# A change to a kernel

A Trainium2 kernel in raw Bass. Each change is traced through the code before it is run; then its result is given, and at the end why.

## The inputs

The reference program's inputs, by name, type and shape:

~~~text
x: float32 [8, 64, 256]
ctx_1024: float32 [8, 1024, 256]
mask_BxSxS2_ik1: int32 [8, 64, 1024]
L0_xattn_w_q: float32 [256, 256]
L0_xattn_w_k: float32 [256, 256]
L0_xattn_w_v: float32 [256, 256]
L0_xattn_w_o: float32 [256, 256]
L0_xattn_b_q: float32 [256]
L0_xattn_b_k: float32 [256]
L0_xattn_b_v: float32 [256]
L0_xattn_b_o: float32 [256]
L0_attn_log_dt: float32 [256, 1]
L0_attn_inv_w_real: float32 [256, 16]
L0_attn_w_imaginary: float32 [256, 16]
L0_attn_B: float32 [256, 16, 2]
L0_attn_P: float32 [1, 256, 16, 2]
L0_attn_C: float32 [256, 16, 2]
L0_attn_D: float32 [256]
L0_ffn_keys: float32 [16, 256]
L0_ffn_w1: float32 [16, 1024, 256]
L0_ffn_b1: float32 [16, 1024]
L0_ffn_w2: float32 [16, 256, 1024]
L0_ffn_b2: float32 [16, 256]
L0_ffn_rw: float32 [16, 256]
L0_ffn_rb: float32 [16]
L1_xattn_gamma: float32 [256]
L1_xattn_beta: float32 [256]
L1_attn_W_in: float32 [1024, 256]
L1_attn_W_out: float32 [256, 512]
L1_attn_W_sB: float32 [16, 512]
L1_attn_W_sC: float32 [16, 512]
L1_attn_W_sD1: float32 [128, 512]
L1_attn_W_sD2: float32 [512, 128]
L1_attn_conv_w: float32 [512, 1, 4]
L1_attn_conv_b: float32 [512]
L1_attn_A_param: float32 [512, 16]
L1_attn_D_param: float32 [512]
L1_ffn_gate_w: float32 [8, 256]
L1_ffn_wg: float32 [8, 128, 256]
L1_ffn_wu: float32 [8, 128, 256]
L1_ffn_wd: float32 [8, 256, 128]
L1_ffn_sg: float32 [128, 256]
L1_ffn_su: float32 [128, 256]
L1_ffn_sd: float32 [256, 128]
~~~

## The kernel

This version passes the check below. Parts that the changes do not touch are left out, as marked.

~~~python
from contextlib import ExitStack
import concourse.bass as bass
import numpy as np
from concourse import mybir
F32 = mybir.dt.float32
F32R = mybir.dt.float32r
I32 = mybir.dt.int32
ACT = mybir.ActivationFunctionType
ALU = mybir.AluOpType
AX = mybir.AxisListType
P = 128
B, S, D = 8, 64, 256
KEYS = 1024
TOK = B * S
TC = TOK // P
# ... lines 16 to 19 left out
PAIRS, PAIR_W = HPC // 2, 2 * DH
EPS = 1e-5
NSTATE, MODES = 16, 5
E0, TOP0, F0 = 16, 4, 1024
FC = F0 // P
# ... lines 25 to 27 left out
CC = DI // P
NEG = -9000000000000000.0
EW = 2 * DC * F0
UNITS = FC
# ... lines 32 to 37 stand in the diff
FB = 3
LAYERS = 6
Q_BANKS, FIRST_BANKS = (2, 3, 5, 6), (4, 7)
KEYS_AT, VALUES_AT, NEXT_KEYS_AT = (0, 2), (1, 3, 5, 7), (4, 6)
EARLY = 2
UNITS1 = CC * GROUPS
HELD_BANKS, Y_BANK, GATE_BANK, B_BANKS, C_BANK = (0, 2), 2, 3, (6, 3), 7
EARLY_IN = 1
X_BANKS, X1_BANKS = (6, 7), (4, 5)
UP_BANKS, DOWN_BANKS, TURN_BANK = (0, 1, 7), (4, 5), 6
STACKS = D // 64
STAGE_AT, PHASE_AT, PLAN_END = 51 * 1024, 83 * 1024, 207 * 1024
def columns(widths):
    at, out = 0, {}
    for name, width in widths:
        out[name] = (at, at + width)
        at += width
    return out, at
FIRST, FIRST_W = columns([("wq", DC * 2 * D), ("bq", STACKS), ("wk", DC * D), ("bk", DC), ("wv", DC * D)])
# ... lines 57 to 60 left out
LATER, LATER_W = columns([
    ("wo", DC * D), ("log_dt", DC), ("inv_w", DC * NSTATE), ("w_im", DC * NSTATE), ("B", DC * NSTATE * 2),
    ("P", DC * NSTATE * 2), ("C", DC * NSTATE * 2), ("D", DC), ("keys", DC * E0), ("rw", DC * E0),
    ("b1", E0 * FC), ("w_in", DC * 2 * DI), ("w_sbc", CC * 2 * NSTATE), ("w_sd1", CC * DISCR), ("w_sd2", DI),
# ... lines 65 to 78 left out
    def step(self, ins):
        self.mark(ins)
        self.settle()
# ... lines 82 to 86 left out
def build(nc, d, out):
    ctx = ExitStack()
    with ctx:
        names = set()
        def sem(name):
            assert name not in names
            names.add(name)
            return ctx.enter_context(nc.semaphore(name))
        base = -(-nc.sbuf_base // 64) * 64
        place = {"common": base, "stage": base + STAGE_AT, "phase": base + PHASE_AT}
        ends = {"common": place["stage"], "stage": place["phase"], "phase": base + PLAN_END}
        def sb(region, name, shape, dt=F32):
            width = int(np.prod(shape[1:])) * 4
            at = place[region]
            place[region] = at + -(-width // 64) * 64
            assert place[region] <= ends[region], (name, region, place[region] - ends[region])
            return nc.alloc_sbuf_tensor_at(name, shape, dt, offset=at)
# ... lines 104 to 108 left out
        X = sb("common", "X", [P, TC, D])
# ... lines 110 to 115 left out
        taps = sb("common", "taps", [P, B, DC])
        key_sum = sb("common", "key_sum", [P, DC, E0])
        key_sq = sb("common", "key_sq", [P, DC, E0])
        stat2 = sb("common", "stat2", [P, TC, 4])
# ... lines 120 to 125 stand in the diff
        for k in range(2):
            ctx_hi.append(sb("stage", f"ctx_hi{k}", [P, DC, KEYS], F32R))
            ctx_lo.append(sb("stage", f"ctx_lo{k}", [P, DC, KEYS], F32R))
        top = place["phase"]
        ctx_raw = sb("phase", "ctx_raw", [P, DC, KEYS])
        w_kv = [[sb("phase", f"w_{n}_{part_of}", [P, DC, D], F32R) for part_of in ("hi", "lo")] for n in "kv"]
        k_stack = sb("phase", "k_stack", [P, STACKS, KEYS], F32R)
        V = sb("phase", "V", [P, KC, D])
        probs = [sb("phase", f"probs{k}", [P, KEYS]) for k in range(2)]
        probsT = [sb("phase", f"probsT{k}", [P, KC, PAIRS, P]) for k in range(DC)]
        q_part = [sb("phase", f"q_{n}", [P, STACKS, TOK], F32R) for n in ("hi", "lo")]
        q_stack = [sb("phase", f"q_stack_{n}", [P, STACKS, 4, S], F32R) for n in ("hi", "lo")]
        negmax_raw = [sb("phase", f"negmax_raw{k}", [P, 1]) for k in range(2)]
        negmax = [sb("phase", f"negmax{k}", [P, 1]) for k in range(2)]
        sums = [sb("phase", f"sums{k}", [P, PAIRS]) for k in range(DC)]
        inv_sums = [sb("phase", f"inv_sums{k}", [P, PAIRS]) for k in range(DC)]
        inv_diag = sb("phase", "inv_diag", [P, PAIRS, P])
        own = sb("phase", "own", [P, 2, S])
        attn = sb("phase", "attn", [P, DC, P])
        s4 = {n: sb("phase", "s4_" + n, [P, DC * NSTATE]) for n in ("wr", "wi", "ew")}
        s4v = sb("phase", "s4_v", [P, 7, DC * NSTATE])
        s4t = sb("phase", "s4_t", [P, DC * NSTATE])
        s4g = [sb("phase", f"s4_g{k}", [P, MODES, DC * NSTATE]) for k in range(6)]
        s4p = sb("phase", "s4_p", [P, 8, MODES * DC, NSTATE])
        s4s = sb("phase", "s4_s", [P, 14, MODES, DC])
        s4dt = sb("phase", "s4_dt", [P, DC])
# ... lines 152 to 160 stand in the diff
        sumsq = sb("phase", "sumsq", [P, TC])
        rank = sb("phase", "rank", [P, TC, E0])
        best = sb("phase", "best", [P, TC])
# ... lines 164 to 170 stand in the diff
        shift = sb("phase", "shift", [P, E0])
        shifted = sb("phase", "shifted", [P, TC, E0])
        slot = sb("phase", "slot", [P, TC, E0])
# ... lines 174 to 184 stand in the diff
        above = sb("phase", "above", [P, TC, E0, E0])
        tied = sb("phase", "tied", [P, TC, E0, E0])
        squares = sb("phase", "squares", [P, TC, D])
        place["common"], common_end = base, place["common"]
        zero = sb("common", "zero", [P, TILES * D // 8])
# ... lines 190 to 195 left out
        slots = sb("common", "slots", [P, TC * TOP0], I32)
        owner = sb("common", "owner", [1, OVER], I32)
        gate_top = sb("common", "gate_top", [P, TC, TOP0])
        assert place["common"] <= base + FIRST_W * 4
        place["common"] = common_end
        x_slots = nc.dram_tensor("x_slots", (TILES * P, D), F32, kind="Internal").ap()
        y_slots = nc.dram_tensor("y_slots", (TILES * P, D), F32, kind="Internal").ap()
        place["phase"] = top
        place["stage"] = base + STAGE_AT
        mask = [sb("phase", f"mask{k}", [P, KEYS], I32) for k in range(2)]
        ctxT2, ctxN2 = [], []
        for p in range(TC):
            ctxT2.append(sb("phase" if p else "stage", f"ctxT2{p}", [P, 2, DC, KEYS]))
            ctxN2.append(sb("phase" if p else "stage", f"ctxN2{p}", [P, 2, KC, D]))
        probs2 = [sb("phase", f"probs2{k}", [P, KEYS]) for k in range(2)]
        probsT2 = sb("phase", "probsT2", [P, KC, P])
        mask += [sb("phase", f"mask{p}", [P, KEYS], I32) for p in range(2, TC)]
        place["phase"] = top
        place["stage"] = base + STAGE_AT
        Bbc = sb("phase", "Bbc", [P, NSTATE, TOK])
        Cbc = sb("phase", "Cbc", [P, NSTATE, TOK])
        a_pad = sb("phase", "a_pad", [P, CC, B, S + KER - 1])
        aT = sb("phase", "aT", [P, CC, TOK])
        gT = sb("phase", "gT", [P, CC, TOK])
        delta = sb("phase", "delta", [P, CC, TOK])
        drive = sb("phase", "drive", [P, CC, TOK])
        conv_acc = sb("phase", "conv_acc", [P, CC, TOK])
        gated_sum = sb("phase", "gated_sum", [P, TOK])
        bc = sb("stage", "bc", [4 * NSTATE, TOK], F32R)
        two_hot = sb("stage", "two_hot", [4 * NSTATE, 2 * NSTATE], F32R)
        lowT = sb("stage", "lowT", [P, TOK])
        acc = lowT
        inject = [sb("stage", f"inject{k}", [P, GS, TOK]) for k in range(2)]
        shown = [sb("stage", f"shown{k}", [P, GS, TOK]) for k in range(2)]
        wf = [sb("phase", f"wf{k}", [P, 3 * D]) for k in range(FB)]
        place["phase"] = top
        f_hi = [sb("phase", f"f_hi{k}", [P, 3 * D], F32R) for k in range(FB)]
        f_lo = [sb("phase", f"f_lo{k}", [P, 3 * D], F32R) for k in range(FB)]
        x1_hi = sb("phase", "x1_hi", [P, DC, TOK], F32R)
        x1_lo = sb("phase", "x1_lo", [P, DC, TOK], F32R)
        act_f = [sb("phase", f"act_f{k}", [P, TOK]) for k in range(FB)]
        hid_f = [sb("phase", f"hid_f{k}", [P, TOK]) for k in range(FB)]
        hid_hi = [sb("phase", f"hid_hi{k}", [P, TOK], F32R) for k in range(FB)]
        hid_lo = [sb("phase", f"hid_lo{k}", [P, TOK], F32R) for k in range(FB)]
        logits1 = sb("phase", "logits1", [P, TC, ROUTED1])
        above1 = sb("phase", "above1", [P, TC, ROUTED1, ROUTED1])
        tied1 = sb("phase", "tied1", [P, TC, ROUTED1, ROUTED1])
        rank1 = sb("phase", "rank1", [P, TC, ROUTED1])
        best1 = sb("phase", "best1", [P, TC])
        gate1 = sb("phase", "gate1", [P, TC, E1])
        banks = ctx.enter_context(nc.psum_tensor("banks", [P, 8, 512], F32))
        def pb(i):
            return banks[:, i, :] if isinstance(i, int) else banks[:, bass.ds(i, 1), :].rearrange("p a n -> p (a n)")
        def two(i):
            return banks[:, 2 * i:2 * i + 2, :].rearrange("p a n -> p (a n)")
        loaded = {n: sem("loaded_" + n) for n in ("x", "first", "table", "later", "rows", "b2")}
        ctx_loaded = sem("ctx_loaded")
        raw_loaded = [sem(f"raw_loaded{k}") for k in range(WB)]
        stored = sem("stored")
        dve_step, pool_step = sem("dve_step"), sem("pool_step")
# ... lines 256 to 259 left out
        q_done, q_hi_ready, q_lo_ready, heads_ready = sem("q_done"), sem("q_hi_ready"), sem("q_lo_ready"), sem("heads_ready")
        w_hi_ready, w_lo_ready, ctx_hi_ready, ctx_lo_ready = (
            sem(n) for n in ("w_hi_ready", "w_lo_ready", "ctx_hi_ready", "ctx_lo_ready"))
# ... lines 263 to 275 left out
        rows_loaded = [sem(f"rows_loaded{k}") for k in range(len(X_PIECES) - 1)]
        y_stored = [sem(f"y_stored{k}") for k in range(YB)]
        gathered = [sem(f"gathered{t}") for t in range(TC)]
# ... lines 279 to 284 stand in the diff
        maskneg_ready, scores2_done, max2_ready, exp2_done = (
            sem(n) for n in ("maskneg_ready", "scores2_done", "max2_ready", "exp2_done"))
        turned2, left2_ready, right2_ready, mixed_done = (sem(n) for n in ("turned2", "left2_ready", "right2_ready", "mixed_done"))
# ... lines 288 to 310 left out
        def raw_loads(k):
            return 16 * len(range(k, TILES, WB))
        def y_stores(k):
            return 16 * len(range(k, TILES, YB))
        def norm_of(k, t):
            return TC * (k - 1) + t + 1
        def piece_at(b, step, last=False):
            return 8 * b + (3 + step - sum(last and step > at for at in NEXT_KEYS_AT))
        block = ctx.enter_context(nc.Block())
        @block.sync
        def _(sp):
            sp.dma_start(X[:], d["x"].rearrange("(c p) n -> p c n", p=P)).then_inc(loaded["x"], 16)
            sp.dma_start(table[:], d["table"]).then_inc(loaded["table"], 16)
            sp.dma_start(first[:], d["first"]).then_inc(loaded["first"], 16)
            sp.dma_start(ctx_raw[:], d["ctxT"][0]).then_inc(ctx_loaded, 16)
            sp.dma_start(rows[:], d["rows"]).then_inc(loaded["rows"], 16)
            sp.dma_start(later[:], d["later"]).then_inc(loaded["later"], 16)
            sp.dma_start(b2[:], d["b2"]).then_inc(loaded["b2"], 16)
            with sp.Fori(0, B - 1) as n:
                sp.wait_ge(ctx_lo_ready, DC * n + DC)
                sp.dma_start(ctx_raw[:], d["ctxT"][bass.ds(n + 1, 1)].rearrange("a p c n -> p (a c) n")).then_inc(ctx_loaded, 16)
            def expert(i):
                if i < E0:
                    of = d["w0"][i]
                else:
                    if i == E0:
                        sp.wait_ge(slots_ready, 2)
                    e = sp.value_load(owner[0:1, i - E0:i - E0 + 1], min_val=0, max_val=E0 - 1)
                    of = d["w0"][bass.ds(e, 1)].rearrange("a p n -> p (a n)")
                sp.dma_start(raw[i % WB][:], of).then_inc(raw_loaded[i % WB], 16)
            def context(p):
                sp.dma_start(ctxT2[p][:], d["ctxT"][2 * p:2 * p + 2].rearrange("b p c n -> p b c n"))\
                    .then_inc(ctxT2_loaded[p], 16)
                sp.dma_start(ctxN2[p][:], d["ctxN"][2 * p:2 * p + 2].rearrange("b p k n -> p b k n"))\
                    .then_inc(ctxN2_loaded[p], 16)
            for k, pieces in enumerate((piece_at(B - 2, VALUES_AT[-1]), 8 * B)):
                sp.wait_ge(proj_done, pieces)
                expert(k + 1)
            sp.wait_ge(x_updated, 1)
            sp.wait_ge(pads_ready, 1)
            sp.dma_start(x_slots.rearrange("(p a) n -> p (a n)", p=P).rearrange("p (k n) -> p k n", k=8), over(zero[:], 8, 1))\
                .then_inc(zeroed, 16)
            sp.wait_ge(taps_ready, 1)
# ... lines 354 to 361 stand in the diff
            for i in range(TILES):
                sp.wait_ge(down_done, UNITS * (i + 1))
                if i + WB < TILES:
                    expert(i + WB)
                if i == TILES - 4:
                    context(0)
                if i == TILES - 2:
# ... lines 369 to 374 stand in the diff
            sp.wait_ge(x_updated, 4)
            for k in range(FB):
                sp.dma_start(wf[k][:], d["w1"][k]).then_inc(wf_loaded[k], 16)
            with sp.Fori(0, E1 // FB - 1) as n:
                for k in range(FB):
                    sp.wait_ge(f_lo_ready, FB * n + (k + 1))
                    sp.dma_start(wf[k][:], d["w1"][bass.ds(FB * n + (FB + k), 1)].rearrange("a p n -> p (a n)"))\
                        .then_inc(wf_loaded[k], 16)
            sp.wait_ge(x_updated, LAYERS)
            sp.dma_start(out.rearrange("(c p) n -> p c n", p=P), X[:]).then_inc(stored, 16)
            sp.wait_ge(stored, 16)
        @block.gpsimd
        def _(pool):
# ... lines 388 to 392 left out
            def split_heads(b):
                for g in range(STACKS):
                    pool.wait_ge(q_lo_ready, g + 1)
                    if not (isinstance(b, int) and b == 0):
                        pool.wait_ge(scores_done, 8 * b + (2 * g - 6))
                    for q, to in zip(q_part, q_stack):
                        last = nc.gpsimd.tensor_tensor(
                            to[:, g], over(q[:, g, bass.ds(b * S, S)], 4, 1).bitcast(F32), over(part(table, TABLE, "quad"), S, 2),
# ... lines 401 to 408 left out
            def context_low(b, k):
                for c in range(DC):
                    pool.wait_ge(ctx_hi_ready, DC * b + (c + 1))
                    nc.gpsimd.tensor_tensor(ctx_lo[k][:, c, :], ctx_raw[:, c, :], ctx_hi[k][:, c, :].bitcast(F32), ALU.subtract)\
# ... lines 413 to 535 left out
                nc.gpsimd.tensor_tensor(taps[:, 0, :], taps[:, 0, :], part(later, LATER, "D"), add).then_inc(taps_ready, 1)
# ... lines 537 to 539 left out
            for j, n in enumerate(("wk", "wv")):
                pool.wait_ge(w_hi_ready, j + 1)
                nc.gpsimd.tensor_tensor(w_kv[j][1][:], part(first, FIRST, n).rearrange("p (c n) -> p c n", c=DC),
                                        w_kv[j][0][:].bitcast(F32), ALU.subtract).then_inc(w_lo_ready, 1)
# ... lines 544 to 576 left out
            pool.wait_ge(zeroed, 16)
            pool.wait_ge(slots_ready, 1)
            for t in range(TC):
                for j in range(TOP0):
# ... lines 581 to 596 stand in the diff
                for j in range(TOP0):
                    k = TOP0 * t + j
                    nc.gpsimd.indirect_dma_start(y_rows[:, k, :], None, y_slots, bass.IndirectOffsetOnAxis(slots[:, k:k + 1], 0))\
# ... lines 600 to 605 stand in the diff
            pool.wait_ge(x_updated, 4)
            nc.gpsimd.memset(a_pad[:, :, :, 0:KER - 1], 0.0).then_inc(pads_ready, 1)
            def injected(m):
                for g in range(GROUPS):
# ... lines 610 to 632 left out
            def split_low1(n):
                for k in range(FB):
                    pool.wait_ge(f_hi_ready, FB * n + (k + 1))
                    nc.gpsimd.tensor_tensor(f_lo[k][:], wf[k][:], f_hi[k][:].bitcast(F32), ALU.subtract).then_inc(f_lo_ready, 1)
# ... lines 637 to 642 left out
        def _(act):
            def transposed(k):
                act.wait_ge(xt_done, 2 * k - 1)
                nc.scalar.activation(xnT[:, 0, :], pb(0), ACT.Copy).then_inc(xt0_ready, 1)
            def token_high(k, in_banks, to, ready, low_ready):
                for c in range(DC):
                    act.wait_ge(xt_done, 2 * k - 1 + c)
                    nc.scalar.activation(to[:, c, :], pb(in_banks[c]), ACT.Copy).then_inc(ready, 1)
                act.wait_ge(low_ready, 1)
                nc.scalar.activation(xnT[:, 0, :], pb(in_banks[0]), ACT.Copy).then_inc(xt0_ready, 1)
            def context_high(b, k):
                act.wait_ge(ctx_loaded, 16 * b + 16)
                for c in range(DC):
                    nc.scalar.activation(ctx_hi[k][:, c, :], ctx_raw[:, c, :], ACT.Copy).then_inc(ctx_hi_ready, 1)
            def key_piece(piece, c, half, bank=4):
                act.wait_ge(proj_done, piece)
                for g in range(2):
                    at = slice(64 * g, 64 * g + 64)
                    nc.scalar.activation(k_stack[at, DC * c + g, half * 512:(half + 1) * 512], pb(bank)[at, :], ACT.Identity,
                                         bias=part(first, FIRST, "bk")[at, c:c + 1]).then_inc(k_hi_ready, 1)
# ... lines 663 to 679 left out
            def second_half(b, i):
                c, j = divmod(i, PAIRS)
                act.wait_ge(t_done, 16 * b + 2 * i + 2)
                nc.scalar.activation(probsT[c][:, KC // 2:KC, j, :], pb(6).rearrange("p (k n) -> p k n", n=P),
                                     ACT.Copy).then_inc(pt1_ready, 1)
            act.wait_ge(loaded["first"], 16)
            for j, n in enumerate(("wk", "wv")):
                nc.scalar.activation(w_kv[j][0][:], part(first, FIRST, n).rearrange("p (c n) -> p c n", c=DC), ACT.Copy)\
                    .then_inc(w_hi_ready, 1)
            transposed(1)
            context_high(0, 0)
            for g in range(STACKS):
                act.wait_ge(q_done, g + 1)
                nc.scalar.activation(q_part[0][:, g, :], pb(Q_BANKS[g]), ACT.Identity, bias=part(first, FIRST, "bq")[:, g:g + 1])\
                    .then_inc(q_hi_ready, 1)
# ... lines 695 to 711 left out
                nc.scalar.activation(squares[:, t, :], xn[:, t, :], ACT.Square, accum_out=sumsq[:, t:t + 1]).then_inc(ssq_ready, 1)
            act.wait_ge(xt_done, 5)
            nc.scalar.activation(xnT[:, 0, :], pb(X_BANKS[0]), ACT.Copy).then_inc(xt0_ready, 1)
# ... lines 715 to 720 stand in the diff
                else:
                    if i == E0:
                        act.wait_ge(slots_ready, 2)
                    at = act.value_load(owner[0:1, i - E0:i - E0 + 1], min_val=0, max_val=E0 - 1) * UNITS
# ... lines 725 to 734 stand in the diff
                        .then_inc(gateT_ready, 1)
            act.wait_ge(early_turned, 1)
            nc.scalar.activation(xnT[:, :, 0:P], pb(7)[:, 0:DC * P].rearrange("p (c n) -> p c n", c=DC), ACT.Copy).then_inc(early_ready, 1)
            act.wait_ge(xt_done, 7)
            nc.scalar.activation(xnT[:, 0, P:TOK], pb(4)[:, P:TOK], ACT.Copy).then_inc(xt0_ready, 1)
            def weights2(p):
                k = p % 2
                act.wait_ge(max2_ready, p + 1)
                nc.scalar.activation(probs2[k][:], probs2[k][:], ACT.Exp, bias=stat2[:, p, 0:1], scale=1.0 / 16,
                                     accum_out=stat2[:, p, 1:2]).then_inc(exp2_done, 1)
            def right_half(p):
# ... lines 746 to 748 left out
                nc.scalar.activation(probsT2[:, KC // 2:KC, :], pb(5).rearrange("p (k n) -> p k n", n=P), ACT.Copy)\
# ... lines 750 to 756 left out
            early = slice(0, TOK - P)
            act.wait_ge(early_turned, 2)
            for c in range(DC):
                nc.scalar.activation(xnT[:, c, early], pb(c)[:, early], ACT.Copy).then_inc(early_ready, 1)
            act.wait_ge(xt_done, 9)
            nc.scalar.activation(xnT[:, 0, TOK - P:TOK], pb(0)[:, TOK - P:TOK], ACT.Copy).then_inc(xt0_ready, 1)
# ... lines 763 to 767 left out
            for m in range(CC):
                act.wait_ge(ag_done, m + 1)
                nc.scalar.activation(conv_acc[:, m, :], pb(2 + m), ACT.Identity, scale=conv_w[:, m, KER - 1:KER],
                                     bias=part(later, LATER, "conv_b")[:, m:m + 1]).then_inc(first_tap, 1)
                nc.scalar.activation(a_pad[:, m, :, KER - 1:], pb(2 + m).rearrange("p (b s) -> p b s", b=B), ACT.Copy)\
# ... lines 773 to 779 left out
            nc.scalar.activation(lowT[:], pb(7), ACT.Copy).then_inc(low_ready, 1)
# ... lines 781 to 791 left out
            nc.scalar.activation(bc[0:2 * NSTATE, :], pb(6)[0:2 * NSTATE, :], ACT.Copy).then_inc(bc_hi_ready, 1)
            act.wait_ge(exp_soft, CC)
            for m in range(CC):
                nc.scalar.activation(drive[:, m, :], drive[:, m, :], ACT.Ln, bias=ones[:, 0:1]).then_inc(soft_ready, 1)
            def rows_of_b(g):
                for s in range(GS):
                    act.wait_ge(Bbc_done, GS * g + s + 1)
                    nc.scalar.activation(Bbc[:, GS * g + s, :], pb(B_BANKS[s]), ACT.Copy).then_inc(Bbc_ready[s], 1)
            def row_of_c(g):
                act.wait_ge(Cbc_done, GS * g + 2)
                nc.scalar.activation(Cbc[:, GS * g + 1, :], pb(C_BANK), ACT.Copy).then_inc(Cbc_ready[1], 1)
            def decays(m, g):
# ... lines 804 to 810 left out
                for s in range(GS):
                    at = NSTATE * m + GS * g + s
# ... lines 813 to 834 left out
            def split_high1(n, k, in_loop=True):
# ... lines 836 to 838 left out
                nc.scalar.activation(f_hi[k][:], wf[k][:], ACT.Copy).then_inc(f_hi_ready, 1)
# ... lines 840 to 843 left out
            def expert1(n, k, last=False):
# ... lines 845 to 852 left out
                nc.scalar.activation(hid_hi[k][:], hid_f[k][:], ACT.Copy).then_inc(hid_hi_ready, 1)
# ... lines 854 to 863 left out
        def _(dve):
            order = Order(dve, dve_step)
            def norm_stats(k, t):
                nc.vector.bn_stats(stats[:, t, :], X[:, t, :]).then_inc(stats_ready, 1)
# ... lines 868 to 873 left out
            def norm_tile(k, t):
                dve.wait_ge(rstd_ready, norm_of(k, t))
                nc.vector.tensor_scalar(xn[:, t, :], X[:, t, :], moments[:, t, 0:1], rstd[:, t:t + 1],
                                        ALU.subtract, ALU.mult).then_inc(xn_ready, 1)
# ... lines 878 to 889 left out
            def token_low(k, in_banks, high, high_ready, to, ready):
                for c in range(DC):
                    dve.wait_ge(high_ready, c + 1)
                    nc.vector.tensor_tensor(to[:, c, :], pb(in_banks[c]), high[:, c, :].bitcast(F32), ALU.subtract).then_inc(ready, 1)
# ... lines 894 to 899 left out
            nc.vector.tensor_tensor(X[:], X[:], over(part(rows, ROWS, "bo"), TC, 1), ALU.add).then_inc(tile_added, 1)
            bq, bk, bv = part(first, FIRST, "bq"), part(first, FIRST, "bk"), part(rows, ROWS, "bv")
            dve.wait_ge(loaded["first"], 16)
            for g in range(STACKS):
                dve.wait_ge(q_hi_ready, g + 1)
                nc.vector.scalar_tensor_tensor(q_part[1][:, g, :], pb(Q_BANKS[g]), bq[:, g:g + 1], q_part[0][:, g, :].bitcast(F32),
                                               ALU.add, ALU.subtract).then_inc(q_lo_ready, 1)
            def key_piece(k_piece, c, half, bank=4):
                cols = slice(half * 512, (half + 1) * 512)
                for g in range(2):
                    at, to = slice(64 * g, 64 * g + 64), slice(64 - 64 * g, 128 - 64 * g)
# ... lines 911 to 931 left out
            def gather(b, par, c):
# ... lines 933 to 940 left out
                nc.vector.tensor_reduce(attn[:, c, par * S:(par + 1) * S], own[:].rearrange("p h s -> p s h"),
                                        AX.X, ALU.add).then_inc(attn_ready, 1)
# ... lines 943 to 947 left out
            def batch(b, par, last, tile=None):
                later_one = not (isinstance(b, int) and b == 0)
                for i in range(8):
                    dve.wait_ge(scores_done, 8 * b + (i + 1))
                    nc.vector.tensor_reduce(negmax_raw[i % 2][:], two(i % 2),
                                            AX.X, ALU.max, negate=True).then_inc(raw_max, 1)
# ... lines 954 to 1053 left out
            def centre():
                order.step(nc.vector.tensor_reduce(best[:], logits[:], AX.X, ALU.max))
                nc.vector.tensor_tensor(logits[:], logits[:], over(best[:], E0, 2), ALU.subtract).then_inc(centred, 1)
            def count_within():
# ... lines 1058 to 1060 left out
                order.mark(nc.vector.tensor_tensor(chosen[:], over(nth[:], TOP0, 2),
                                                   over(over(inc[:, 0:TOP0], TC, 1), E0, 3), ALU.is_equal))
            def place_rows():
# ... lines 1064 to 1066 left out
                order.step(nc.vector.tensor_tensor(past[:], over(total, TOP0 - 1, 2), over(by_tile[:, 0:TOP0 - 1], E0, 1), ALU.is_gt))
                order.step(nc.vector.tensor_reduce(extra[:], past[:], AX.X, ALU.add))
                order.step(nc.vector.tensor_tensor_scan(extra_sum[:], unit[:, 0:E0], extra[:], 0.0, ALU.mult, ALU.add))
                order.step(nc.vector.tensor_tensor(shift[:], extra_sum[:], extra[:], ALU.subtract))
# ... lines 1071 to 1073 left out
                order.step(nc.vector.tensor_tensor(gate_of[:], chosen[:], over(slot[:], TOP0, 2), ALU.mult))
                order.step(nc.vector.tensor_reduce(slot_f[:], gate_of[:], AX.X, ALU.add))
                nc.vector.tensor_copy(slots[:], slot_f[:].rearrange("p t j -> p (t j)")).then_inc(slots_ready, 1)
            def owners():
                order.step(nc.vector.tensor_tensor(ended[:], over(extra_sum[0:1, :], OVER, 1), over(inc[0:1, 0:OVER], E0, 2), ALU.is_lt))
                order.step(nc.vector.tensor_reduce(owner_f[:], ended[:], AX.X, ALU.add))
                nc.vector.tensor_scalar(owner[:], owner_f[:], float(E0 - 1), None, ALU.min).then_inc(slots_ready, 1)
            def gates():
                dve.wait_ge(gate_exp, 1)
                order.step(nc.vector.tensor_tensor(gate[:], gate[:], rank[:], ALU.mult))
                order.step(nc.vector.tensor_reduce(best[:], gate[:], AX.X, ALU.add))
                order.step(nc.vector.reciprocal(best[:], best[:]))
                nc.vector.tensor_tensor(gate[:], gate[:], over(best[:], E0, 2), ALU.mult).then_inc(gate_ready, 1)
                dve.wait_ge(gate_ready, 1)
                order.step(nc.vector.tensor_tensor(gate_of[:], chosen[:], over(gate[:], TOP0, 2), ALU.mult))
                order.step(nc.vector.tensor_reduce(gate_top[:], gate_of[:], AX.X, ALU.add))
            def take_rows(i):
                dve.wait_ge(rows_turned, i + 1)
# ... lines 1092 to 1097 stand in the diff
                    dve.wait_ge(y_stored[i % YB], 16 * (i // YB))
                nc.vector.tensor_copy(y_tile[i % YB][:], pb(DOWN_BANKS[i % 2])[:, 0:D]).then_inc(y_taken, 1)
            dve.wait_ge(x_updated, 2)
# ... lines 1101 to 1103 left out
            for _ in router():
                pass
            count_within()
            centre()
# ... lines 1108 to 1123 stand in the diff
                    order.step(nc.vector.scalar_tensor_tensor(X[:, t, :], y_rows[:, TOP0 * t + j, :], gate_top[:, t, j:j + 1],
                                                              X[:, t, :], ALU.mult, ALU.add))
            for t in range(TC):
                combine(t)
# ... lines 1128 to 1134 left out
            def greatest(p):
# ... lines 1136 to 1140 left out
                order.step(nc.vector.tensor_tensor(probs2[k][:], two(k), mask[p][:].bitcast(F32), ALU.add))
                order.step(nc.vector.tensor_reduce(stat2[:, p, 0:1], probs2[k][:], AX.X, ALU.max))
# ... lines 1143 to 1148 left out
            def normalise(p):
                dve.wait_ge(exp2_done, p + 1)
                order.step(nc.vector.tensor_scalar(stat2[:, p, 1:2], stat2[:, p, 1:2], stat2[:, p, 1:2], EPS, ALU.mult, ALU.mult))
                raw, scaled = pb(6 + p % 2)[:, 0:D], xn[:, p, :]
                dve.wait_ge(mixed_done, p + 1)
                order.step(nc.vector.bn_stats(stats[:, p, :], raw))
                order.step(nc.vector.bn_aggr(moments[:, p, :], stats[:, p, :]))
                nc.vector.tensor_tensor(stat2[:, p, 2:3], moments[:, p, 1:2], stat2[:, p, 1:2], ALU.add).then_inc(pair_var_ready, 1)
                nc.vector.scalar_tensor_tensor(scaled, raw, moments[:, p, 0:1], part(rows, ROWS, "gamma"),
                                               ALU.subtract, ALU.mult).then_inc(mixed_taken, 1)
                dve.wait_ge(mixed_taken, p + 1)
                dve.wait_ge(pair_rstd_ready, p + 1)
                order.mark(nc.vector.scalar_tensor_tensor(X[:, p, :], scaled, stat2[:, p, 3:4], X[:, p, :], ALU.mult, ALU.add))
# ... lines 1162 to 1213 left out
            nc.vector.tensor_tensor(bc[2 * NSTATE:4 * NSTATE, :], pb(6)[0:2 * NSTATE, :], bc[0:2 * NSTATE, :].bitcast(F32),
                                    ALU.subtract).then_inc(bc_ready, 1)
# ... lines 1216 to 1233 left out
            for m in range(CC):
                for g in range(GROUPS):
                    n = GROUPS * m + g
                    held = two(HELD_BANKS[g % 2])
# ... lines 1238 to 1266 left out
            def centre_logits():
# ... lines 1268 to 1270 left out
                nc.vector.tensor_tensor(logits1[:], raw_logits, over(best1[:], ROUTED1, 2), ALU.subtract).then_inc(centred1, 1)
# ... lines 1272 to 1287 left out
            def hidden1_low(n, k):
                dve.wait_ge(hid_hi_ready, FB * n + (k + 1))
                nc.vector.tensor_tensor(hid_lo[k][:], hid_f[k][:], hid_hi[k][:].bitcast(F32), ALU.subtract).then_inc(hid_lo_ready, 1)
# ... lines 1291 to 1324 left out
        def _(pe):
            def mm(o, lhsT, rhs, start, stop):
                return nc.tensor.matmul(o, lhsT, rhs, start=start, stop=stop)
# ... lines 1328 to 1377 left out
            def weigh(b, c, q):
# ... lines 1379 to 1387 left out
                for kc in (2 * q, 2 * q + 1):
                    for j in range(PAIRS):
                        at = c * P + PAIR_W * j
# ... lines 1391 to 1407 left out
            def batch(b, par, last, tile=None):
                later_one = not (isinstance(b, int) and b == 0)
                for i in range(8):
# ... lines 1411 to 1413 left out
                    pe.wait_ge(heads_ready, STACKS * b + (g + 1))
# ... lines 1415 to 1442 left out
            pe.wait_ge(w_lo_ready, 2)
# ... lines 1444 to 1466 left out
            def turn_rows(i):
                if i in X_PIECES:
                    pe.wait_ge(rows_loaded[X_PIECES.index(i)], 16)
# ... lines 1470 to 1473 left out
                last.then_inc(rows_turned, 1)
            def up(n):
                i, u = divmod(n, UNITS)
# ... lines 1477 to 1495 stand in the diff
                mm(pb(3)[:, 0:TC * E0], earlier[:, 0:P], sel, True, False)
                for t in range(1, TC):
                    mm(pb(3)[:, t * E0:TC * E0], ones, sel[:, 0:(TC - t) * E0], False, t == TC - 1)
                for t in range(TC):
                    last = mm(pb(3)[:, TC * E0:(TC + 1) * E0], ones, sel[:, t * E0:(t + 1) * E0], t == 0, t == TC - 1)
                last.then_inc(counted, 1)
            def route():
# ... lines 1503 to 1505 left out
                for t in range(TC):
                    for c in range(DC):
                        mm(pb(2)[:, t * E0:(t + 1) * E0], xnT[:, c, t * P:(t + 1) * P], key_sum[:, c, :], c == 0, c == DC - 1)
                for c in range(DC):
                    last = mm(pb(2)[:, TC * E0:(TC + 1) * E0], ones, key_sq[:, c, :], c == 0, c == DC - 1)
# ... lines 1511 to 1516 left out
            for n in range(TILES * UNITS):
                i, u = divmod(n, UNITS)
                if u == 0 and i + 1 < TILES:
                    turn_rows(i + 1)
# ... lines 1521 to 1532 stand in the diff
                        last = mm(pb(2 + t // 2)[:, (t % 2) * D:(t % 2 + 1) * D], gateT[:, t, :], b2[:], True, True)
                    last.then_inc(bias_done, 1)
            pe.wait_ge(xn_ready, norm_of(4, 0))
# ... lines 1536 to 1539 left out
            def score2(p):
# ... lines 1541 to 1547 left out
                for half in range(2):
                    if p == 0 and half:
                        transpose_tokens(4, range(1, TC), (4, 5))
                    for c in range(DC):
                        for b in range(2):
                            last = mm(pb(2 * k + half)[64 * b:64 * b + 64, :], xnT[:, c, p * P + S * b:p * P + S * (b + 1)],
# ... lines 1554 to 1596 left out
            for m in range(CC):
                project_in(pb(2 + m), m, slice(TOK - P if m < EARLY_IN else 0, TOK)).then_inc(ag_done, 1)
# ... lines 1599 to 1613 left out
            for m in range(CC):
                pe.wait_ge(a_ready, m + 1)
                mm(pb(2 + m), w_sd2[:, m * P:(m + 1) * P], lowT[:], True, True).then_inc(step_done, 1)
# ... lines 1617 to 1757 left out
def _layouts(x, ctx_1024, mask_BxSxS2_ik1, **w):
# ... lines 1759 to 1775 left out
    b1 = g["L0_ffn_b1"].reshape(E0, FC, P).transpose(2, 0, 1)
# ... lines 1777 to 1809 left out
~~~

## The check

Each version is built for the chip and then run in the instruction-level simulator with its race detector on. The run must end, and the outputs must be finite and agree with the reference within bounds. A version can fail by a data race, a semaphore race, a deadlock, NaN or inf, wrong values, a read of memory that it has not written, or a refusal by the build. The simulator fills memory that was never written with NaN and refuses most reads of bytes that still belong to an earlier tile.

## Change 1, to the kernel above

~~~diff
--- before.py
+++ after.py
@@ -32,6 +32,8 @@
 OVER = E0 - 1
 TILES = E0 + OVER
 WB, HB, YB = 5, 4, 4
+SPLIT_AT = (2, 4)
+GATES_AT, TURN_GATES_AT, BIAS_AT = 0, 0, 1
 X_PIECES = (0, 4, 14, TILES)
 GS = 2
 GROUPS = NSTATE // GS
@@ -120,6 +122,7 @@
         exp_a = sb("common", "exp_a", [P, CC * NSTATE])
         ident = part(table, TABLE, "ident")
         ones = part(table, TABLE, "ones")
+        raw_at = [place["stage"], place["stage"] + EW * 4]
         staged = [sb("stage", f"raw{k + 1}", [P, EW]) for k in range(2)]
         place["stage"] = base + STAGE_AT
         ctx_hi, ctx_lo = [], []
@@ -152,9 +155,12 @@
         s4l = [sb("phase", f"s4_l{k}", [P, B, DC, MODES]) for k in range(2)]
         place["phase"] = top
         conv = [sb("phase", f"conv{k}", [P, DC, TOK]) for k in range(2)]
+        raw_at += [place["phase"] + EW * 4 * k for k in range(3)]
+        raw_at = raw_at[-1:] + raw_at[:-1]
         raw = staged + [sb("phase", f"raw{k % WB}", [P, EW]) for k in range(3, WB + 1)]
         raw = raw[-1:] + raw[:-1]
-        mid = [sb("phase", f"mid{k}", [P, P]) for k in range(HB)]
+        mid_hi = [sb("phase", f"mid_hi{k}", [P, P], F32R) for k in range(HB)]
+        mid_lo = [sb("phase", f"mid_lo{k}", [P, P], F32R) for k in range(HB)]
         xT = [sb("phase", f"xT{k}", [P, DC, P]) for k in range(2)]
         y_tile = [sb("phase", f"y_tile{k}", [P, D]) for k in range(YB)]
         logits = sb("phase", "logits", [P, TC, E0])
@@ -164,7 +170,6 @@
         gate = sb("phase", "gate", [P, TC, E0])
         gateT = sb("phase", "gateT", [E0, TC, P])
         nth = sb("phase", "nth", [P, TC, E0])
-        chosen = sb("phase", "chosen", [P, TC, TOP0, E0])
         past = sb("phase", "past", [P, E0, TOP0 - 1])
         extra = sb("phase", "extra", [P, E0])
         extra_sum = sb("phase", "extra_sum", [P, E0])
@@ -174,11 +179,14 @@
         slot_f = sb("phase", "slot_f", [P, TC, TOP0])
         ended = sb("phase", "ended", [1, OVER, E0])
         owner_f = sb("phase", "owner_f", [1, OVER])
-        gate_of = sb("phase", "gate_of", [P, TC, TOP0, E0])
         assert place["phase"] <= top + 72 * 1024, place["phase"] - top
         place["phase"] = top + 72 * 1024
         aliased = place["phase"]
         x_rows = sb("phase", "x_rows", [P, TILES, D])
+        w2_hi = [sb("phase", f"w2_hi{k}", [P, EW // 2], F32R) for k in range(2)]
+        chosen = sb("phase", "chosen", [P, TC, TOP0, E0])
+        gate_of = sb("phase", "gate_of", [P, TC, TOP0, E0])
+        w2_lo = [nc.alloc_sbuf_tensor_at(f"w2_lo{k}", [P, EW // 2], F32R, offset=at + EW * 2) for k, at in enumerate(raw_at)]
         place["phase"] = aliased
         y_rows = sb("phase", "y_rows", [P, TC * TOP0, D])
         place["phase"] = aliased
@@ -279,6 +287,8 @@
         keys_ready, logits_done, ssq_ready = sem("keys_ready"), sem("logits_done"), sem("ssq_ready")
         centred, gate_exp, gate_ready = sem("centred"), sem("gate_exp"), sem("gate_ready")
         gate_turned, gateT_ready, bias_done = (sem(n) for n in ("gate_turned", "gateT_ready", "bias_done"))
+        mid_hi_ready, mid_lo_ready, mid_before = q_hi_ready, q_lo_ready, STACKS
+        w2_hi_ready, w2_lo_ready, w2_before = w_hi_ready, w_lo_ready, 2
         up_done, gelu_done, down_done = sem("up_done"), sem("gelu_done"), sem("down_done")
         mask_loaded = sem("mask_loaded")
         ctxT2_loaded, ctxN2_loaded, wf_loaded = raw_loaded[1:], rows_loaded + [zeroed], y_stored[:FB]
@@ -354,8 +364,10 @@
             for i in (0, 3, 4):
                 expert(i)
             sp.wait_ge(x_updated, 2)
-            for m in range(TC):
-                sp.dma_start(mask[m][:], d["mask"][m * P:(m + 1) * P]).then_inc(mask_loaded, 16)
+            def masks(of):
+                for m in of:
+                    sp.dma_start(mask[m][:], d["mask"][m * P:(m + 1) * P]).then_inc(mask_loaded, 16)
+            masks(range(2))
             sp.wait_ge(scattered, 16 * TC * TOP0)
             for k, (a, b) in enumerate(zip(X_PIECES, X_PIECES[1:])):
                 sp.dma_start(x_rows[:, a:b, :], x_slots.rearrange("(t p) n -> p t n", p=P)[:, a:b, :]).then_inc(rows_loaded[k], 16)
@@ -369,6 +381,7 @@
                     context(1)
                 sp.wait_ge(y_taken, i + 1)
                 sp.dma_start(y_slots[i * P:(i + 1) * P, :], y_tile[i % YB][:]).then_inc(y_stored[i % YB], 16)
+            masks(range(2, TC))
             context(2)
             sp.wait_ge(x_updated, 3)
             context(3)
@@ -581,16 +594,25 @@
                     k = TOP0 * t + j
                     nc.gpsimd.indirect_dma_start(x_slots, bass.IndirectOffsetOnAxis(slots[:, k:k + 1], 0), xn[:, t, :], None)\
                         .then_inc(scattered, 16)
+            def down_low(i):
+                for h in range(2):
+                    pool.wait_ge(w2_hi_ready, w2_before + 2 * i + h + 1)
+                    cols = slice(h * EW // 4, (h + 1) * EW // 4)
+                    nc.gpsimd.tensor_tensor(w2_lo[i % WB][:, cols], raw[i % WB][:, EW // 2:][:, cols], w2_hi[i % 2][:, cols].bitcast(F32),
+                                            ALU.subtract).then_inc(w2_lo_ready, 1)
             def mask_term(p):
-                pool.wait_ge(mask_loaded, 16 * TC)
+                pool.wait_ge(mask_loaded, 16 * (2 if p < 2 else TC))
                 nc.gpsimd.tensor_scalar(mask[p][:].bitcast(F32), mask[p][:], 0, NEG * 16, ALU.is_equal, ALU.mult)\
                     .then_inc(maskneg_ready, 1)
             def rstd_of_pair(p):
                 pool.wait_ge(pair_var_ready, p + 1)
                 nc.gpsimd.tensor_tensor(stat2[:, p, 3:4], stat2[:, p, 2:3], part(table, TABLE, "minus_half")[:, 0:1], ALU.pow)\
                     .then_inc(pair_rstd_ready, 1)
-            for p in range(TC):
-                mask_term(p)
+            down_low(0)
+            for i in range(1, TILES):
+                down_low(i)
+                if i <= 2:
+                    mask_term(i - 1)
             for k in range(YB):
                 pool.wait_ge(y_stored[k], y_stores(k))
             for t in range(TC):
@@ -600,6 +622,8 @@
                         .then_inc(gathered[t], 16)
             for t in range(TC):
                 rstd_of(4, t)
+            for p in range(2, TC):
+                mask_term(p)
             for p in range(TC):
                 rstd_of_pair(p)
                 rstd_of(5, p)
@@ -715,6 +739,15 @@
             act.wait_ge(centred, 1)
             nc.scalar.activation(gate[:], logits[:], ACT.Exp).then_inc(gate_exp, 1)
             b1 = part(later, LATER, "b1")
+            def down_high(i, h):
+                if h == 0:
+                    act.wait_ge(raw_loaded[i % WB], 16 * (i // WB + 1))
+                    if i >= 2:
+                        act.wait_ge(down_done, UNITS * (i - 1))
+                cols = slice(h * EW // 4, (h + 1) * EW // 4)
+                nc.scalar.activation(w2_hi[i % 2][:, cols], raw[i % WB][:, EW // 2:][:, cols], ACT.Copy).then_inc(w2_hi_ready, 1)
+            for h in range(2):
+                down_high(0, h)
             for i in range(TILES):
                 if i < E0:
                     at = UNITS * i
@@ -725,10 +758,10 @@
                 for u in range(UNITS):
                     n = UNITS * i + u
                     act.wait_ge(up_done, n + 1)
-                    if n >= HB:
-                        act.wait_ge(down_done, n - (HB - 1))
-                    nc.scalar.activation(mid[n % HB][:], pb(UP_BANKS[n % 3])[:, 0:P], ACT.Gelu,
-                                         bias=b1[:, bass.ds(at + u, 1)]).then_inc(gelu_done, 1)
+                    held = pb(UP_BANKS[n % 3])[:, 0:P]
+                    nc.scalar.activation(held, held, ACT.Gelu, bias=b1[:, bass.ds(at + u, 1)]).then_inc(gelu_done, 1)
+                    if u in SPLIT_AT and i + 1 < TILES:
+                        down_high(i + 1, SPLIT_AT.index(u))
                 if i == 0:
                     act.wait_ge(gate_turned, 1)
                     nc.scalar.activation(gateT[:], pb(3)[0:E0, :].rearrange("e (t n) -> e t n", t=TC), ACT.Copy)\
@@ -1092,6 +1125,14 @@
                 if i >= 2:
                     dve.wait_ge(up_done, UNITS * (i - 1))
                 nc.vector.tensor_copy(xT[i % 2][:].rearrange("p c n -> p (c n)"), pb(TURN_BANK)[:, 0:DC * P]).then_inc(xT_ready, 1)
+            def take_mid(n):
+                held = pb(UP_BANKS[n % 3])[:, 0:P]
+                dve.wait_ge(gelu_done, n + 1)
+                if n >= HB:
+                    dve.wait_ge(down_done, n - (HB - 1))
+                nc.vector.tensor_copy(mid_hi[n % HB][:], held).then_inc(mid_hi_ready, 1)
+                dve.wait_ge(mid_hi_ready, mid_before + n + 1)
+                nc.vector.tensor_tensor(mid_lo[n % HB][:], held, mid_hi[n % HB][:].bitcast(F32), ALU.subtract).then_inc(mid_lo_ready, 1)
             def take_tile(i):
                 dve.wait_ge(down_done, UNITS * (i + 1))
                 if i >= YB:
@@ -1108,16 +1149,21 @@
             order.settle()
             place_rows()
             owners()
-            gates()
             take_rows(0)
             for i in range(TILES):
-                if i + 1 < TILES:
-                    take_rows(i + 1)
-                if i == 1:
-                    dve.wait_ge(bias_done, 1)
-                    order.step(nc.vector.tensor_tensor(
-                        X[:], X[:], banks[:, 2:4, :].rearrange("p a (t n) -> p (a t) n", n=D), ALU.add))
-                take_tile(i)
+                for u in range(UNITS):
+                    take_mid(UNITS * i + u)
+                    if u == 0 and i:
+                        take_tile(i - 1)
+                    if u == 2 and i + 1 < TILES:
+                        take_rows(i + 1)
+                    if i == GATES_AT and u == 3:
+                        gates()
+                    if i == BIAS_AT and u == 4:
+                        dve.wait_ge(bias_done, 1)
+                        order.step(nc.vector.tensor_tensor(
+                            X[:], X[:], banks[:, 2:4, :].rearrange("p a (t n) -> p (a t) n", n=D), ALU.add))
+            take_tile(TILES - 1)
             def combine(t):
                 dve.wait_ge(gathered[t], 16 * TOP0)
                 for j in range(TOP0):
@@ -1477,19 +1523,23 @@
                 if u == 0:
                     pe.wait_ge(raw_loaded[i % WB], 16 * (i // WB + 1))
                     pe.wait_ge(xT_ready, i + 1)
-                if n >= 3:
-                    pe.wait_ge(gelu_done, n - 2)
                 for c in range(DC):
                     at = c * F0 + u * P
                     last = mm(pb(UP_BANKS[n % 3])[:, 0:P], raw[i % WB][:, at:at + P], xT[i % 2][:, c, :], c == 0, c == DC - 1)
                 last.then_inc(up_done, 1)
             def down(n):
                 i, u = divmod(n, UNITS)
-                pe.wait_ge(gelu_done, n + 1)
+                if u % (UNITS // 2) == 0:
+                    pe.wait_ge(w2_lo_ready, w2_before + 2 * i + u // (UNITS // 2) + 1)
+                pe.wait_ge(mid_lo_ready, mid_before + n + 1)
                 if u == 0 and i >= 2:
                     pe.wait_ge(y_taken, i - 1)
-                at = EW // 2 + u * D
-                mm(pb(DOWN_BANKS[i % 2])[:, 0:D], mid[n % HB][:], raw[i % WB][:, at:at + D], u == 0, u == UNITS - 1).then_inc(down_done, 1)
+                cols = slice(u * D, (u + 1) * D)
+                w_hi, w_lo = w2_hi[i % 2][:, cols], w2_lo[i % WB][:, cols]
+                h_hi, h_lo = mid_hi[n % HB][:], mid_lo[n % HB][:]
+                for k, (h, w) in enumerate(((h_hi, w_hi), (h_hi, w_lo), (h_lo, w_hi))):
+                    last = mm(pb(DOWN_BANKS[i % 2])[:, 0:D], h, w, u == 0 and k == 0, u == UNITS - 1 and k == 2)
+                last.then_inc(down_done, 1)
             def count_rows():
                 pe.wait_ge(sel_ready, 1)
                 sel = rank[:].rearrange("p t e -> p (t e)")
@@ -1521,12 +1571,12 @@
                 if n + 2 < TILES * UNITS:
                     up(n + 2)
                 down(n)
-                if i == 0 and u == 5:
+                if i == TURN_GATES_AT and u == 5:
                     pe.wait_ge(gate_ready, 1)
                     for t in range(TC):
                         last = nc.tensor.transpose(pb(3)[0:E0, t * P:(t + 1) * P], gate[:, t, :], ident)
                     last.then_inc(gate_turned, 1)
-                if i == 1 and u == 2:
+                if i == BIAS_AT and u == 2:
                     pe.wait_ge(gateT_ready, 1)
                     pe.wait_ge(loaded["b2"], 16)
                     for t in range(TC):
~~~

### Trace

1. The diff, in order.
 - Constants SPLIT_AT, GATES_AT, TURN_GATES_AT and BIAS_AT are added.
 - `raw_at` records the byte offsets of the five raw buffers.
 - `mid` becomes `mid_hi` and `mid_lo` in F32R.
 - `chosen` and `gate_of` move behind `x_rows`, `w2_hi` is new there, and `w2_lo` lies over the second half of each raw buffer.
 - q_hi_ready, q_lo_ready, w_hi_ready and w_lo_ready get second lives.
 - SP loads masks 2 and 3 after the tile loop.
 - Pool gains `down_low` and its mask terms are rearranged.
 - ACT gains `down_high`, and Gelu works in place in PSUM.
 - DVE gains `take_mid`, and gates, rows, bias and tile are reordered.
 - PE loses the gelu wait in `up`, and `down` becomes three F32R matmuls.

2. Offsets of `w2_lo`. EW = 2·2·1024 = 4096 floats, 16384 bytes. `raw_at` starts as raw1, raw2 in stage, then adds phase + 0, 16384, 32768, taken after `conv`, which are raw3, raw4, raw0. Both lists rotate by one, so index k is raw k in each. `offset=at + EW * 2` is byte 8192, the middle of the buffer, and EW//2 floats are 8192 bytes. The alias is exactly the w2 half, and `down_low` subtracts each element onto its own address.

3. Space. Within the first 72 KiB, `mid` grows by 2048 bytes while `chosen` and `gate_of` (1024 each) leave, so the sum is unchanged. Behind it: x_rows 31744 + w2_hi 16384 + 1024 + 1024 = 50176. With 83 KiB + 72 KiB before it, the end is 204 KiB, under 207 KiB.

4. Who else holds the w2_hi bytes? Relative to `aliased`, w2_hi is 31744..48128, chosen and gate_of 48128..50176. y_rows (16384) and above/tied/squares (12288) stay inside x_rows. In the later layout, ctxN2[3] is 16384..32768, probs2 32768..40960, probsT2 ..45056, mask[2] and mask[3] 45056..53248. So mask 2 and 3 hit w2_hi[1], chosen and gate_of. `masks(range(2, TC))` follows the SP waits for down_done 248 and y_taken 31. PE has then read all w2_hi; Pool's reads precede w2_lo_ready, which PE waited on; DVE passed gates, whose uses of `chosen` and `gate_of` are each settled by `order.step`, before y_taken. Ordered.

5. Can the split mask wait be met by other increments? `mask_term(0)` waits for 32. The other two loads are issued only after down_done 248, which needs down_low(30), later on Pool than mask_term(0) and (1). So 32 means the first two loads. The wait for 64 comes after the gathers, and SP issues those loads without needing x_updated 3, so no cycle arises.

6. Reused semaphores. q_hi_ready receives 4 ACT increments, all awaited by DVE (`q_hi_ready, g + 1`) before DVE begins to add; q_lo_ready has 4 from DVE, w_hi_ready 2 from ACT, w_lo_ready 2 from Pool. Offsets STACKS = 4 and 2 match. First trip: take_mid(0) waits for 5, PE for mid_lo 5 and w2_lo 3. Last: 4 + 248 = 252 and 2 + 62 = 64. Old waits lie in the first layer, before x_updated. Left-out lines may hold further aliases; none is printed.

7. PE lost `gelu_done, n - 2`. Does up(n+2) overwrite a bank still being read? The bank of n+2 is that of n-1. In the loop up(n+2) follows down(n-1), which waited for mid_lo_ready 4 + n, so DVE's last read of held(n-1) is complete. At n = 1, up(3) takes bank 0 after mid_lo of 0. ACT's in-place Gelu precedes DVE by gelu_done. The three banks 0, 1, 7 therefore have one user each at a time, as the Trainium skill's PSUM page requires for two engines.

8. Buffers of four. take_mid(4) writes slot 0 after down_done 1, so down(0) has read it; take_mid(247) waits for 244. mid_lo reads mid_hi after a wait on its own increment, which closes the same-engine read-after-write that the Trainium skill's VectorE page warns of. It has one PSUM input.

9. w2_hi has two slots. down_high(2,0), run in tile 1 after u = 2, waits for down_done 8, so tile 0 has left slot 0. down_high(30,0) waits for 232, tiles 0..28 finished. Halves: columns 0..1023 and 1024..2047; `down` with u = 0..3 uses the first, 4..7 the second, matching `u // 4`. raw is reloaded by SP after down_done of the tile, hence after Pool's write and PE's reads.

10. Deadlock, middle tile i. DVE: take_mid(8i), take_tile(i-1) needing down_done 8i, whose mid is already made; then mids 1 and 2; take_rows(i+1), whose turn is issued at n = 8i before up(8i+2). The part of turn_rows left out presumably guards bank 6 with an earlier xT_ready; the printed order has take_rows(i) a tile earlier. up(8i+8) is at n = 8i+6, after take_rows(i+1) can finish. ACT in tile i waits after u = 2 for down_done 8i and a raw load issued some four tiles before. No cycle.

11. First tiles. gates run after take_mid(3); PE wants gate_ready after down(5), which needs take_mid(5), behind gates. ACT makes gateT after Gelu 7. PE runs bias after down(10); DVE waits for bias_done after take_mid(12), which needs up(12), issued at n = 10 ahead of the bias, and down_done 9. Closed. Banks 2 and 3 are not used by the up or down loop.

12. Tail. take_tile(30) follows the loop. context(0) at i = 27 covers raw1 and raw2 (tiles 26, 27); context(1) at 29 covers raw3, raw4; context(2) raw0 and mid, after down_done 248. It also covers y_tile, still read by the last stores on the same SP queue; the Trainium skill's DMA page says a later descriptor's completion implies earlier ones in that engine's queue finished reading.

13. Operands. Both down operands are F32R tensors written as F32R by DVE, ACT and Pool; output is 256 fp32 columns in one bank. start is only on u = 0, k = 0, stop on u = 7, k = 2. The dropped term lo·lo is tiny.

14. The forecast is a pass. The riskiest access is the late load of masks 2 and 3 over w2_hi, closed by the waits for down_done and y_taken at the last tile. What remains open is left-out uses of the reused semaphores.

Verdict before the run: it passes the check (chance of passing: 83 in 100).

### Result

The version passed the check. It also gave the right result on a Trainium2 chip.

## Why change 1 passed

A near version failed with a data race:

~~~text
RaceCondition: Single-core race (core 0)
WRITE(chosen_152) without proper synchronization with prior op WRITE(mask2_186) that updates mask_loaded to 48, but this WRITE only waited on mask_loaded >= 0. The prior op is SDMA packets on HWDGE queue of SP (qSPDynamicHW) engines 0,1,2,3,4,5,6,7,8,9,10,11,12,13,14,15 (#22 on engine 0).
Prior Instruction I-276 :  SP DMACopy out=[dt.int32@mask2_186_set:[[1024, 128], [1, 1024]]] in=[dt.int32@in_mask_set+262144:[[1024, 128], [1, 1024]]] queue=qSPDynamicHW mode=Copy oob_is_err=True cce_op=AluOpType.bypass single_packet=False ant_dge_precooked=True  update:S[mask_loaded]+=16
[cut]
~~~

From that version to this one:

~~~diff
--- before.py
+++ after.py
@@ -365,6 +365,8 @@
                 expert(i)
             sp.wait_ge(x_updated, 2)
-            for m in range(TC):
-                sp.dma_start(mask[m][:], d["mask"][m * P:(m + 1) * P]).then_inc(mask_loaded, 16)
+            def masks(of):
+                for m in of:
+                    sp.dma_start(mask[m][:], d["mask"][m * P:(m + 1) * P]).then_inc(mask_loaded, 16)
+            masks(range(2))
             sp.wait_ge(scattered, 16 * TC * TOP0)
             for k, (a, b) in enumerate(zip(X_PIECES, X_PIECES[1:])):
@@ -380,4 +382,5 @@
                 sp.wait_ge(y_taken, i + 1)
                 sp.dma_start(y_slots[i * P:(i + 1) * P, :], y_tile[i % YB][:]).then_inc(y_stored[i % YB], 16)
+            masks(range(2, TC))
             context(2)
             sp.wait_ge(x_updated, 3)
@@ -599,5 +602,5 @@
                                             ALU.subtract).then_inc(w2_lo_ready, 1)
             def mask_term(p):
-                pool.wait_ge(mask_loaded, 16 * TC)
+                pool.wait_ge(mask_loaded, 16 * (2 if p < 2 else TC))
                 nc.gpsimd.tensor_scalar(mask[p][:].bitcast(F32), mask[p][:], 0, NEG * 16, ALU.is_equal, ALU.mult)\
                     .then_inc(maskneg_ready, 1)
@@ -609,5 +612,5 @@
             for i in range(1, TILES):
                 down_low(i)
-                if i <= TC:
+                if i <= 2:
                     mask_term(i - 1)
             for k in range(YB):
@@ -620,4 +623,6 @@
             for t in range(TC):
                 rstd_of(4, t)
+            for p in range(2, TC):
+                mask_term(p)
             for p in range(TC):
                 rstd_of_pair(p)
~~~

The easiest place to break was the new home of `chosen`, `gate_of` and `w2_hi` behind `x_rows`. Relative to `aliased`, `w2_hi[1]` is 39936..48128, `chosen` 48128..49152 and `gate_of` 49152..50176. In the later layout mask 2 is 45056..49152 and mask 3 is 49152..53248, on the same bytes.

The near version issued all four mask loads after only `sp.wait_ge(x_updated, 2)`. The third load raises `mask_loaded` to 48. The message says the DVE write to `chosen` waited on `mask_loaded >= 0`, so nothing ordered it with the load into mask 2. By the code either landing order does damage: the load spoils `chosen`, or `chosen` and `w2_hi` spoil the mask before `mask_term` reads it (not run separately).

Here `masks(range(2))` loads only masks 0 and 1 early, which lie in the first 8192 phase bytes. `masks(range(2, TC))` follows the loop's last `sp.wait_ge(down_done, UNITS * (i + 1))` (248) and `sp.wait_ge(y_taken, i + 1)` (31), after gates and every `w2_hi` use. Pool matches: `16 * (2 if p < 2 else TC)` lets terms 0 and 1 go at 32, so `down_low` is not stuck behind loads that themselves need 248. The deciding rule, that a compute engine's write and a DMA's write to overlapping bytes need proper synchronization (for this SP load and DVE write, an ordering wait), comes from the message; the overlap comes from the code.

The trace in hindsight. The forecast was right. Step 4 decided it: it found masks 2 and 3 on the bytes of `w2_hi[1]`, `chosen` and `gate_of`, and closed it with the SP waits for 248 and 31. Step 5 closed the matching Pool wait and the possible cycle. Step 10 guessed at the guard in `turn_rows`; step 6 left further semaphore aliases open in left-out lines. Step 12's store-before-load order also needs both DMAs to put a given partition on the same engine, which it did not establish; the skill page says nothing orders DMAs across engines. The passing check settles that no race, deadlock or semaphore fault was reported; the chip run settles only that its result was right.

To carry over. When a buffer moves into an aliased region, compute its byte range against every later tenant and find the wait that holds back each tenant's first access, by a DMA or by a compute engine, or, where it is a DMA that only follows an earlier DMA's read in the same ring, that ring's order. If a load is delayed for this, recheck the thresholds and place of the instructions that wait for it.
